# Tail of the FFN: separate SBUF row tiles for the last two batches' residual rows, loaded ahead into the finished `sums` area, with reworked output stores

A Trainium2 kernel in raw Bass, reviewed for correctness before it was run.

## The reference

~~~python
import numpy as np
import jax
import jax.numpy as jnp
def _softmax(x, axis=-1):
    return jax.nn.softmax(x, axis=axis)
def _gelu(x):
    return jax.nn.gelu(x, approximate=True)
def _silu(x):
    return jax.nn.silu(x)
def _sigmoid(x):
    return jax.nn.sigmoid(x)
def _layernorm(x, axis=-1, eps=1e-05):
    m = jnp.mean(x, axis=axis, keepdims=True)
    v = jnp.var(x, axis=axis, keepdims=True)
    return (x - m) / jnp.sqrt(v + eps)
def _scatter_add(tgt, idx, src, axis=0):
    return tgt.at[idx].add(src)
def _segment_sum(src, seg, n):
    return jax.ops.segment_sum(src, seg, n)
kernel_name = 'mk_xattn_ffn_d1_seqx_r4_6010e0'
def setup_inputs(seed: int=0):
    np.random.seed(seed)
    _w = jnp.asarray
    def _rec_inputs():
        import jax
        import jax.numpy as jnp
        _rk = jax.random.key(seed)
        x = -0.0003929 + 0.9999 * jax.random.normal(jax.random.fold_in(_rk, 1), (4, 512, 512), jnp.float32)
        _lenS = 512 - jax.random.randint(jax.random.fold_in(_rk, 7), (4,), 0, max(1, 512 // 4) + 1, jnp.int32)
        _lenS2 = 1601 - jax.random.randint(jax.random.fold_in(_rk, 8), (4,), 0, max(1, 1601 // 4) + 1, jnp.int32)
        _ctx_2048P = jax.random.normal(jax.random.fold_in(_rk, 11), (4, 16, 512), jnp.float32)
        _ctx_2048c = jax.random.dirichlet(jax.random.fold_in(_rk, 511), 0.3 * jnp.ones((16,), jnp.float32), (4, 1601))
        _ctx_2048t = jnp.einsum('bsk,bkd->bsd', _ctx_2048c, _ctx_2048P)
        _ctx_2048t = _ctx_2048t * jax.lax.rsqrt(jnp.mean(jnp.square(_ctx_2048t)) + 1e-12) * 0.953939
        ctx_2048 = -0.000514642 + 1.00011 * (_ctx_2048t + 0.3 * jax.random.normal(jax.random.fold_in(_rk, 611), (4, 1601, 512), jnp.float32))
        _validS = jnp.arange(512)[None, :] < _lenS[:, None]
        _validS2 = jnp.arange(1601)[None, :] < _lenS2[:, None]
        _causal = jnp.tril(jnp.ones((512, 512), dtype=bool))
        mask_BxS2_ik0 = jnp.where(jnp.broadcast_to(_validS2[:, :], (4, 1601)), 0, 1).astype(jnp.int32)
        return (x, ctx_2048, mask_BxS2_ik0)
    x, ctx_2048, mask_BxS2_ik0 = _rec_inputs()
    def _L0_xattn_setup():
        import jax, jax.numpy as jnp
        import numpy as np
        import math
        H = 512
        NH = 16
        HD = H // NH
        EPS_LN = 1e-05
        RES_SCALE_MAX = 0.3
        def _nan_clean(x, lim=10000.0):
            return jnp.nan_to_num(x, nan=0.0, posinf=lim, neginf=-lim)
        key = jax.random.key(seed)
        ks = jax.random.split(key, 12)
        B, S, T = (4, 512, 64)
        std = 1.0 / math.sqrt(H)
        return {'hidden_states': jax.random.normal(ks[0], (B, S, H), jnp.float32), 'audio_tokens': jax.random.normal(ks[1], (B, T, H), jnp.float32), 'attention_mask': jax.random.randint(ks[2], (B, T), 0, 2, jnp.int32), 'Wq': jax.random.normal(ks[3], (H, H), jnp.float32) * std, 'bq': jnp.zeros((H,), jnp.float32), 'Wk': jax.random.normal(ks[4], (H, H), jnp.float32) * std, 'bk': jnp.zeros((H,), jnp.float32), 'Wv': jax.random.normal(ks[5], (H, H), jnp.float32) * std, 'bv': jnp.zeros((H,), jnp.float32), 'Wo': jax.random.normal(ks[6], (H, H), jnp.float32) * std, 'bo': jnp.zeros((H,), jnp.float32), 'ln_gamma': jnp.ones((H,), jnp.float32), 'ln_beta': jnp.zeros((H,), jnp.float32), 'residual_scale': jnp.float32(0.05)}
    _L0_xattn_all = _L0_xattn_setup()
    _L0_xattn_in = {k: v for k, v in _L0_xattn_all.items() if k in ('Wq', 'bq', 'Wk', 'bk', 'Wv', 'bv', 'Wo', 'bo', 'ln_gamma', 'ln_beta', 'residual_scale')}
    del _L0_xattn_all
    def _L0_ffn_setup():
        import jax, jax.numpy as jnp
        import numpy as np
        HIDDEN = 512
        INTER = 2048
        SCALE = 64.0
        def fwht(x):
            orig_shape = x.shape
            n = orig_shape[-1]
            x = x.reshape(-1, n)
            h = 1
            while h < n:
                x = x.reshape(-1, n // (2 * h), 2, h)
                a, b = (x[:, :, 0, :], x[:, :, 1, :])
                x = jnp.stack([a + b, a - b], axis=2).reshape(-1, n)
                h *= 2
            return (x / jnp.sqrt(jnp.asarray(n, x.dtype))).reshape(orig_shape)
        key = jax.random.key(seed)
        ks = jax.random.split(key, 8)
        inp = jax.random.normal(ks[0], (4, 512, HIDDEN), dtype=jnp.float32)
        SU_ug = jnp.where(jax.random.bernoulli(ks[1], 0.5, (HIDDEN,)), 1.0, -1.0).astype(jnp.float32)
        SU_dp = jnp.where(jax.random.bernoulli(ks[2], 0.5, (INTER,)), 1.0, -1.0).astype(jnp.float32)
        Wscale_ug = jax.random.uniform(ks[3], (2 * INTER,), jnp.float32, 0.5, 1.5)
        Wscale_dp = jax.random.uniform(ks[4], (HIDDEN,), jnp.float32, 0.5, 1.5)
        W_up = jax.random.normal(ks[5], (INTER, HIDDEN), dtype=jnp.float32) * 0.02
        W_gate = jax.random.normal(ks[6], (INTER, HIDDEN), dtype=jnp.float32) * 0.02
        W_down = jax.random.normal(ks[7], (HIDDEN, INTER), dtype=jnp.float32) * 0.02
        return {'input': inp, 'SU_ug': SU_ug, 'SU_dp': SU_dp, 'Wscale_ug': Wscale_ug, 'Wscale_dp': Wscale_dp, 'W_up': W_up, 'W_gate': W_gate, 'W_down': W_down}
    _L0_ffn_all = _L0_ffn_setup()
    _L0_ffn_in = {k: v for k, v in _L0_ffn_all.items() if k in ('SU_ug', 'SU_dp', 'Wscale_ug', 'Wscale_dp', 'W_up', 'W_gate', 'W_down')}
    del _L0_ffn_all
    return {'x': x, 'ctx_2048': ctx_2048, 'mask_BxS2_ik0': mask_BxS2_ik0, 'L0_xattn_Wq': _L0_xattn_in['Wq'], 'L0_xattn_bq': _L0_xattn_in['bq'], 'L0_xattn_Wk': _L0_xattn_in['Wk'], 'L0_xattn_bk': _L0_xattn_in['bk'], 'L0_xattn_Wv': _L0_xattn_in['Wv'], 'L0_xattn_bv': _L0_xattn_in['bv'], 'L0_xattn_Wo': _L0_xattn_in['Wo'], 'L0_xattn_bo': _L0_xattn_in['bo'], 'L0_xattn_ln_gamma': _L0_xattn_in['ln_gamma'], 'L0_xattn_ln_beta': _L0_xattn_in['ln_beta'], 'L0_xattn_residual_scale': _L0_xattn_in['residual_scale'], 'L0_ffn_SU_ug': _L0_ffn_in['SU_ug'], 'L0_ffn_SU_dp': _L0_ffn_in['SU_dp'], 'L0_ffn_Wscale_ug': _L0_ffn_in['Wscale_ug'], 'L0_ffn_Wscale_dp': _L0_ffn_in['Wscale_dp'], 'L0_ffn_W_up': _L0_ffn_in['W_up'], 'L0_ffn_W_gate': _L0_ffn_in['W_gate'], 'L0_ffn_W_down': _L0_ffn_in['W_down']}
def reference(x, ctx_2048, mask_BxS2_ik0, L0_xattn_Wq, L0_xattn_bq, L0_xattn_Wk, L0_xattn_bk, L0_xattn_Wv, L0_xattn_bv, L0_xattn_Wo, L0_xattn_bo, L0_xattn_ln_gamma, L0_xattn_ln_beta, L0_xattn_residual_scale, L0_ffn_SU_ug, L0_ffn_SU_dp, L0_ffn_Wscale_ug, L0_ffn_Wscale_dp, L0_ffn_W_up, L0_ffn_W_gate, L0_ffn_W_down):
    import jax
    import jax.numpy as jnp
    def _L0_xattn_ref(hidden_states, audio_tokens, attention_mask, Wq, bq, Wk, bk, Wv, bv, Wo, bo, ln_gamma, ln_beta, residual_scale):
        import jax, jax.numpy as jnp
        import numpy as np
        import math
        H = 512
        NH = 16
        HD = H // NH
        EPS_LN = 1e-05
        RES_SCALE_MAX = 0.3
        def _nan_clean(x, lim=10000.0):
            return jnp.nan_to_num(x, nan=0.0, posinf=lim, neginf=-lim)
        B, S, _ = hidden_states.shape
        T = audio_tokens.shape[1]
        hs = _nan_clean(hidden_states).astype(jnp.float32)
        at = _nan_clean(audio_tokens).astype(jnp.float32)
        def proj(x, W, b, L):
            y = x @ W.T + b
            return y.reshape(B, L, NH, HD).transpose(0, 2, 1, 3)
        q = _nan_clean(proj(hs, Wq, bq, S))
        k = _nan_clean(proj(at, Wk, bk, T))
        v = _nan_clean(proj(at, Wv, bv, T))
        scale = max(math.sqrt(HD), 1e-08)
        scores = jnp.einsum('bhsd,bhtd->bhst', q, k) / scale
        scores = jnp.clip(scores, -50.0, 50.0)
        scores = jnp.nan_to_num(scores, nan=0.0, posinf=50.0, neginf=-50.0)
        attend = (attention_mask.astype(jnp.float32) > 0.5)[:, None, None, :]
        scores = jnp.where(attend, scores, -10000.0)
        scores = jnp.clip(scores, -50.0, 50.0)
        probs = jax.nn.softmax(scores, axis=-1)
        probs = jnp.nan_to_num(probs, nan=0.0, posinf=1.0, neginf=0.0)
        probs = probs / (probs.sum(axis=-1, keepdims=True) + 1e-08)
        ctx = jnp.einsum('bhst,bhtd->bhsd', probs, v)
        ctx = ctx.transpose(0, 2, 1, 3).reshape(B, S, H)
        delta = _nan_clean(ctx @ Wo.T + bo)
        rs = jnp.clip(residual_scale, 0.0, RES_SCALE_MAX)
        delta = rs * delta
        mu = delta.mean(axis=-1, keepdims=True)
        var = jnp.mean((delta - mu) ** 2, axis=-1, keepdims=True)
        delta = (delta - mu) / jnp.sqrt(var + EPS_LN) * ln_gamma + ln_beta
        return delta
    def _L0_ffn_ref(input, SU_ug, SU_dp, Wscale_ug, Wscale_dp, W_up, W_gate, W_down):
        import jax, jax.numpy as jnp
        import numpy as np
        HIDDEN = 512
        INTER = 2048
        SCALE = 64.0
        def fwht(x):
            orig_shape = x.shape
            n = orig_shape[-1]
            x = x.reshape(-1, n)
            h = 1
            while h < n:
                x = x.reshape(-1, n // (2 * h), 2, h)
                a, b = (x[:, :, 0, :], x[:, :, 1, :])
                x = jnp.stack([a + b, a - b], axis=2).reshape(-1, n)
                h *= 2
            return (x / jnp.sqrt(jnp.asarray(n, x.dtype))).reshape(orig_shape)
        n = SU_ug.shape[0]
        x = input.reshape(-1, n)
        x = fwht(x * SU_ug) / SCALE
        x_up = x @ W_up.T * (Wscale_ug[:INTER] * SCALE)
        x_gate = x @ W_gate.T * (Wscale_ug[INTER:] * SCALE)
        x = jax.nn.silu(x_gate) * x_up
        x = fwht(x * SU_dp) / SCALE
        x = x @ W_down.T * (Wscale_dp * SCALE)
        return x.reshape(input.shape)
    x = x + _L0_xattn_ref(_layernorm(x, axis=-1), ctx_2048, mask_BxS2_ik0, L0_xattn_Wq, L0_xattn_bq, L0_xattn_Wk, L0_xattn_bk, L0_xattn_Wv, L0_xattn_bv, L0_xattn_Wo, L0_xattn_bo, L0_xattn_ln_gamma, L0_xattn_ln_beta, L0_xattn_residual_scale)
    x = x + _L0_ffn_ref(_layernorm(x, axis=-1), L0_ffn_SU_ug, L0_ffn_SU_dp, L0_ffn_Wscale_ug, L0_ffn_Wscale_dp, L0_ffn_W_up, L0_ffn_W_gate, L0_ffn_W_down)
    return x
_drawn_inputs = setup_inputs
def setup_inputs(seed=0):
    import zlib
    import numpy as np
    out = dict(_drawn_inputs(seed))
    spreads = {'L0_xattn_bq': (0.0, 0.267),
     'L0_xattn_bk': (0.0, 0.8),
     'L0_xattn_bv': (0.0, 0.1),
     'L0_xattn_bo': (0.0, 0.1),
     'L0_xattn_ln_gamma': (1.0, 0.2),
     'L0_xattn_ln_beta': (0.0, 0.1)}
    factors = {'L0_ffn_Wscale_dp': 2.716}
    for name, (base, spread) in spreads.items():
        noise = np.random.default_rng([zlib.crc32(name.encode()), seed]).standard_normal(out[name].shape)
        drawn = base * np.exp(spread * noise) if base else spread * noise
        out[name] = jnp.asarray(drawn.astype(out[name].dtype))
    for name, factor in factors.items():
        out[name] = (out[name] * factor).astype(out[name].dtype)
    return out
~~~

## The kernel before

This version passed the check below.

Parts that the change does not touch are left out, as marked.

~~~python
import numpy as np
import concourse.bass as bass
from concourse import mybir
from contextlib import ExitStack
F32 = mybir.dt.float32
F32R = mybir.dt.float32r
I32 = mybir.dt.int32
ALU = mybir.AluOpType
ACT = mybir.ActivationFunctionType
B, S, H, T = 4, 512, 512, 1601
NH = 16
HD = H // NH
INTER = 2048
P = 128
HC = H // P
ST = S // P
TT = -(-T // P)
TLAST = T - (TT - 1) * P
TE = T + T % 2
TP = TT * P
LOW = float(np.float32(np.exp(-50.0)))
HIGH = float(np.float32(np.exp(50.0)))
EPS = 1e-5
PAIRS = B * NH // 2
class Mem:
    def __init__(self, nc, stack, prefix):
        self.nc, self.stack, self.prefix = nc, stack, prefix
    def sb(self, name, shape, dt=F32):
        return self.stack.enter_context(self.nc.sbuf_tensor(f"{self.prefix}_{name}", shape, dt))
# ... lines 30 to 36 left out
    def ps(self, name, shape, dt=F32):
        return self.stack.enter_context(self.nc.psum_tensor(f"{self.prefix}_{name}", shape, dt))
    def sem(self, name):
        return self.stack.enter_context(self.nc.semaphore(f"{self.prefix}_{name}"))
    def sems(self, name, n):
        return [self.sem(f"{name}{i}") for i in range(n)]
NORM_STEPS = ST + 11
# ... lines 44 to 89 left out
FULL = HC * S
class Room:
    SIZE = 6 * FULL * 4
    BESIDE = {"wo": 0, "ca": 4, "rb": 6, "cs": 8, "d": 4, "xt": 6, "xn": 0, "xT": 2, "xR": 4, "xs": 7}
    LAST = {"wo": 0, "xs": 0, "ca": 4, "d": 4, "cs": 6, "rb": 8, "xn": 6, "xT": 8, "xR": 6}
    def __init__(self, m, slab, banks, place, xt=None):
# ... lines 96 to 105 left out
        self.banks = banks
    def bank(self, n):
        return self.banks[n % len(self.banks)]
    def held(self, n):
        return n - len(self.banks) + 1
class Chain:
    CONSTS = 7
    BOUNCED = HC - 1
    COLS = 4 * S // P
# ... lines 115 to 158 left out
    def store_rows(self, eng, scr, r, b):
        eng.wait_ge(self.x1_done, b * ST + ST)
        eng.dma_start(scr["x1"][b], r.xt).then_inc(self.x1_stored, 16)
    def store_rotated(self, eng, scr, r, b):
        eng.wait_ge(self.xs_hi, b * HC + HC)
# ... lines 164 to 177 left out
    def signs(self, nc, act, r, b):
        for c in range(HC):
            act.wait_ge(self.t_done, b * HC + c + 1)
            nc.scalar.activation(r.xT[:, c], r.bank(c), ACT.Copy, scale=self.su[:, c:c + 1]).then_inc(self.xT_done, 1)
    def butterfly_hi(self, nc, act, r, b):
        for k in range(2):
# ... lines 184 to 187 left out
    def rotated_hi(self, nc, act, r, b):
        for c in range(HC):
            act.wait_ge(self.rot_done, b * HC + c + 1)
            if c == 0 and b < B - 1:
                act.wait_ge(self.x1_stored, b * 16 + 16)
            nc.scalar.activation(r.xs[:, 0, c], r.bank(c), ACT.Copy).then_inc(self.xs_hi, 1)
    def recips(self, nc, dve, b, c):
        dve.wait_ge(self.sum_in, (b * self.BOUNCED + c + 1) * 16)
# ... lines 196 to 214 left out
    def delta(self, nc, dve, r, b, j):
        dve.wait_ge(self.o_done, b * ST + j + 1)
        nc.vector.scalar_tensor_tensor(r.d[:, j], r.bank(j), self.rs[:, 0:1], self.bo[:], ALU.mult, ALU.add).then_inc(self.d_done, 1)
    def stats(self, nc, dve, b, j, src, src_done):
        dve.wait_ge(src_done, b * ST + j + 1)
# ... lines 220 to 263 left out
    def rotated_lo(self, nc, dve, r, b):
        for c in range(HC):
            dve.wait_ge(self.xs_hi, b * HC + c + 1)
            nc.vector.tensor_tensor(r.xs[:, 1, c], r.bank(c), r.xs[:, 0, c].bitcast(F32), ALU.subtract).then_inc(self.xs_lo, 1)
    def out_proj(self, nc, pe, r, b):
        pe.wait_ge(self.wo_in, b * 16 + 16)
        pe.wait_ge(self.c_lo, b * HC + HC)
        for j in range(ST):
            if r.held(j) > 0:
                pe.wait_ge(self.d_done, b * ST + r.held(j))
            split_product(nc, r.bank(j), lambda t, c: r.cs[:, t, c, j * P:(j + 1) * P], lambda t, c: r.wo[:, t, c]).then_inc(self.o_done, 1)
    def transposes(self, nc, pe, r, b, chunks=range(HC)):
        pe.wait_ge(self.xn_done, b * ST + ST)
# ... lines 277 to 282 left out
    def split_rotation(self, nc, pe, r, b):
        pe.wait_ge(self.fly_lo, b * HC + HC)
        for c in range(HC):
# ... lines 286 to 288 left out
            for k in range(2):
                for t in range(2):
                    last = nc.tensor.matmul(r.bank(c), r.had_r[:, c % 2 if k else 0], r.fs[:, t, pair + k],
                                            start=k == 0 and t == 0, stop=k == 1 and t == 1)
            last.then_inc(self.rot_done, 1)
    def rotation(self, nc, pe, r, b):
        pe.wait_ge(self.fly, b * 2 + 2)
        for c in range(HC):
            if r.held(c) > 0:
                pe.wait_ge(self.xs_lo, b * HC + r.held(c))
            pair = c // 2 * 2
            nc.tensor.matmul(r.bank(c), self.had[:, 0], r.xR[:, pair], start=True, stop=False)
            nc.tensor.matmul(r.bank(c), self.had[:, c % 2], r.xR[:, pair + 1], start=False, stop=True).then_inc(self.rot_done, 1)
class DownWeights:
    PARTS = 4
    AHEAD = 1
    IC = INTER // P
    FW = H // PARTS
    PER_BANK = H // FW
    OPS = 2 * (IC.bit_length() - 1) + 1
    def __init__(self, m, slab, ahead, banks, had):
        def tile(name, at, dt=F32):
            return m.at(name, [P, self.IC, self.FW], slab + at * FULL * 4, dt)[:]
        self.ahead_spare, self.ahead_fl = (m.at(n, [P, self.IC, self.FW], at)[:] for n, at in zip(("ahead_spare", "ahead_fl"), ahead))
        self.ahead_in, self.ahead_step, self.ahead_out = (m.sem(n) for n in ("ahead_in", "ahead_step", "ahead_out"))
# ... lines 314 to 363 left out
    def rotation(self, nc, pe, part):
        if part == self.AHEAD:
            pe.wait_ge(self.loaded, (part + 1) * 16)
        else:
            pe.wait_ge(self.fly, (part + 1 - (part > self.AHEAD)) * self.OPS)
        for i, bank in enumerate(self.banks):
            nc.tensor.matmul(bank, self.had[:, 0], self.fl[:, i * self.PER_BANK:(i + 1) * self.PER_BANK], start=True, stop=True).then_inc(self.turned, 1)
    def split_hi(self, nc, act, part):
        for i, bank in enumerate(self.banks):
            act.wait_ge(self.turned, part * len(self.banks) + i + 1)
            nc.scalar.activation(self.hi[:, i * self.PER_BANK:(i + 1) * self.PER_BANK], bank, ACT.Copy).then_inc(self.hi_done, 1)
    def split_lo(self, nc, dve, part):
        for i, bank in enumerate(self.banks):
            own = slice(i * self.PER_BANK, (i + 1) * self.PER_BANK)
            dve.wait_ge(self.hi_done, part * len(self.banks) + i + 1)
            nc.vector.tensor_tensor(self.lo[:, own], bank, self.hi[:, own].bitcast(F32), ALU.subtract).then_inc(self.lo_done, 1)
class Queries:
    ORDER = list(range(1, B)) + [0]
    def __init__(self, m, q, qslab, banks, chain, proj):
        self.wraw = [m.at(f"wraw{i}", [P, HC, H], qslab + i * FULL * 4)[:] for i in range(2)]
        self.targets = [proj.wk, proj.wv]
        self.q, self.banks, self.ident, self.bk = q, banks, chain.ident, proj.bk
# ... lines 386 to 391 left out
    def place(self, m, slab):
        self.targets.append(m.at("wq", [P, 2, HC, H], slab, F32R))
        self.wraw.append(m.at("wraw2", [P, HC, H], slab + 2 * FULL * 4)[:])
        self.xT = m.at("qxT", [P, 2, HC, S], slab + 2 * FULL * 4, F32R)[:]
        self.xt = [m.at(f"qxt{i}", [P, ST, H], slab + (4 + i) * FULL * 4)[:] for i in range(2)]
    def load_weights(self, sp, io, i):
        sp.dma_start(self.wraw[i], io[("wkT", "wvT", "wqT")[i]].rearrange("(c p) n -> p c n", p=P)).then_inc(self.w_in[i], 16)
# ... lines 399 to 401 left out
    def load_rows(self, sp, io, i):
        at_least(sp, self.t_done, (i - 1) * HC)
        sp.dma_start(self.xt[i % 2], io["x"][self.ORDER[i]].rearrange("(n p) h -> p n h", p=P)).then_inc(self.x_in[i % 2], 16)
    def store(self, sp, scr, i):
        sp.wait_ge(self.hi, (i + 1) * HC)
        sp.wait_ge(self.lo, (i + 1) * HC)
        sp.dma_start(scr["q"][self.ORDER[i]], self.q[:].bitcast(F32)).then_inc(self.stored, 16)
    def weights_hi(self, nc, act, i):
        act.wait_ge(self.w_in[i], 16)
# ... lines 411 to 467 left out
GC = 2
PIECE = 2
FROM = list(range(0, TT - 1, PIECE))
NP = len(FROM)
END = FROM[1:] + [TT]
WIDTH = [min(e * P, TE) - t * P for t, e in zip(FROM, END)]
WMAX = max(WIDTH)
assert NP % 2 == 0
MASKED = -1e30
class Projections:
    def __init__(self, m):
        self.slab = m.slab("slab", 7 * FULL * 4)
        self.wk, self.wv = (m.at(n, [P, 2, HC, H], self.slab + i * 2 * FULL * 4, F32R) for i, n in enumerate(("wk", "wv")))
        widths = [max(WIDTH[i::2]) for i in range(2)]
        self.raw = m.at("raw", [P, HC, WMAX], self.slab + 4 * FULL * 4)
        place = self.slab + 4 * FULL * 4 + HC * WMAX * 4
        self.cs = [m.at(f"cs{i}", [P, 2, HC, widths[i]], place + 2 * HC * sum(widths[:i]) * 4, F32R) for i in range(2)]
        assert place + 2 * HC * sum(widths) * 4 <= self.slab + 7 * FULL * 4
        self.bk = m.sb("bk", [P, HC])
        self.maski, self.mbias = m.sb("maski", [P, B, TT], I32), m.sb("mbias", [P, B, TT])
# ... lines 488 to 504 left out
def context(nc, io, scr, proj, chain, hand):
    STEPS = HC * TT
    PAIRS_B = 2 * STEPS
    NSC = 3
    BUFS = (3, 4)
    QP = TT // 2
    SUMS = 2 * QP + 1
    SCALE = 1.0 / float(np.sqrt(HD))
    TURN = (None, 0, 2, 3)
    with ExitStack() as stack:
# ... lines 515 to 519 left out
        ones = m.sb("ones", [P, HD])
        qslab = m.slab("qslab", 2 * FULL * 4)
        q = m.at("q", [P, 2, HC, S], qslab, F32R)
        sc = [m.ps(f"sc{i}", [P, 2, S]) for i in range(NSC)]
# ... lines 524 to 526 left out
        VT = H * 4
# ... lines 528 to 530 left out
        HEADS = 2 * S * 4
# ... lines 532 to 536 left out
        qu.place(m, slab)
        wraw, ws = m.at("wraw", [P, HC, H], slab + 4 * FULL * 4)[:], m.at("ws", [P, 2, HC, H], slab, F32R)[:]
        ugw, ugs = m.at("ugw", [P, 2, HC, GC * P], slab + 5 * FULL * 4)[:], m.at("ugs", [P, 2, 2, HC, GC * P], slab + 2 * FULL * 4, F32R)[:]
        pads, q_in = m.sem("pads"), m.sems("q_in", 2)
        mask_in, mask_done = m.sem("mask_in"), m.sem("mask_done")
# ... lines 542 to 549 left out
        STORES = 2
        def sums_until(g, j):
            return g * SUMS + 2 * j + 2 + (1 if j >= QP - 2 else 0)
        SINGLE = 2 * QP - 2
# ... lines 554 to 559 left out
        with nc.Block() as block:
# ... lines 561 to 669 left out
            def _(act):
# ... lines 671 to 719 left out
                def exp(b, n):
                    N = b * PAIRS_B + n
# ... lines 722 to 809 left out
            def _(dve):
# ... lines 811 to 852 left out
                def clips(b):
                    for n in range(PAIRS_B):
                        N = b * PAIRS_B + n
# ... lines 856 to 947 left out
            def _(pe):
# ... lines 949 to 991 left out
                def values(b, i):
                    c, t = divmod(i, TT)
                    r = rows_of(t)
                    N = b * PAIRS_B + 2 * i
# ... lines 996 to 1013 left out
                def single(b, c):
                    N = (b * STEPS + (c + 1) * TT - 1) * 2
# ... lines 1016 to 1080 left out
class Handover:
    def __init__(self, m, slab):
        self.xs = [m.at(f"xs{i}", [P, 2, HC, S], slab + i * 2 * FULL * 4, F32R) for i in range(2)]
        self.xs1_at, self.ugs_at = slab + 2 * FULL * 4, slab + 4 * FULL * 4
        self.ugs = m.at("ugs0", [P, 2, 2, HC, GC * P], slab + 4 * FULL * 4, F32R)
        self.wds = m.at("wds0", [P, GC, 2, H], slab + 6 * FULL * 4, F32R)
        self.scale, self.signs = m.sb("scale", [P, 2, INTER // P]), m.sb("signs", [P, INTER // P])
        self.xs_in, self.ug_in, self.wd_in = m.sems("xs_in", 2), m.sem("ug0_in"), m.sem("wd_in0")
# ... lines 1089 to 1099 left out
class Sums:
    A11, A12, A22, S1, S2, S3, S4 = range(7)
    ORDER = (1, 5, 6, 2, 7, 3, 4)
    LEFT = {1: A11, 2: A12, 3: S4, 4: A22, 5: S1, 6: S2, 7: S3}
    BANK = {1: 0, 6: 0, 7: 0, 4: 0, 5: 1, 3: 1, 2: 2}
    STEPS = 4
    def __init__(self, m, at):
        self.a, self.whole = (m.at(n, [P, 2, 2, len(self.ORDER), 2, P], at, dt)[:] for n, dt in (("a", F32R), ("a_whole", F32)))
        self.step = m.sem("s_step")
        self.raw_in, self.hi_done, self.lo_done = (m.sems("s_" + n, 2) for n in ("raw_in", "hi_done", "lo_done"))
# ... lines 1110 to 1134 left out
class Turned:
    SPLIT = (1, 3, 2, 4)
    def __init__(self, m, name, pair, over, at):
        self.x1, self.x2 = pair
        self.over = m.at(f"{name}_over", [P, 2, HC, S], over)[:]
        (self.thi, self.tlo), (self.spare, self.sums) = (
            [m.at(f"{name}_{kind}{z}", [P, 3, 2, S], at + z * 3 * FULL * 2, dt)[:] for z in range(2)] for kind, dt in (("t", F32R), ("whole", F32)))
        self.step, self.hi_done, self.lo_done = (m.sem(f"{name}_{n}") for n in ("step", "hi_done", "lo_done"))
    def place(self, n, t):
# ... lines 1144 to 1146 left out
    def right(self, product, t):
        n = {5: 1, 6: 2, 7: 3, 4: 4}
        if product in n:
            return self.place(n[product], t)
        return {1: self.x1[:, t, 0:2], 2: self.x1[:, t, 2:4], 3: self.x2[:, t, 2:4]}[product]
    def add(self, nc, dve, k):
        x1, x2 = (x.bitcast(F32) for x in (self.x1, self.x2))
        x11, t1, t2, t3, t4 = self.spare[:, 0], self.whole(1), self.whole(2), self.whole(3), self.whole(4)
        out, a, b, alu, needs = (
            (x11, x1[:, 0, 0:2], x1[:, 1, 0:2], ALU.add, 0),
            (t3, x2[:, 0, 0:2], x2[:, 1, 0:2], ALU.add, 0),
            (t2, x2[:, 0, 2:4], x2[:, 1, 2:4], ALU.add, 0),
            (t1, t3, x11, ALU.subtract, 2),
            (t3, t2, t3, ALU.subtract, 4),
            (t2, t2, t1, ALU.subtract, 5),
            (t4, x1[:, 0, 2:4], t2, ALU.subtract, 6),
            (t4, t4, x1[:, 1, 2:4], ALU.add, 7))[k]
        at_least(dve, self.step, needs)
        nc.vector.tensor_tensor(out, a, b, alu).then_inc(self.step, 1)
    def split_hi(self, nc, act, n):
        act.wait_ge(self.step, {1: 4, 2: 6, 3: 5, 4: 8}[n])
        nc.scalar.activation(self.place(n, 0), self.whole(n), ACT.Copy).then_inc(self.hi_done, 1)
    def split_lo(self, nc, dve, n):
        dve.wait_ge(self.hi_done, self.SPLIT.index(n) + 1)
        nc.vector.tensor_tensor(self.place(n, 1), self.whole(n), self.place(n, 0).bitcast(F32), ALU.subtract).then_inc(self.lo_done, 1)
def ffn(nc, io, scr, out, chain, hand):
    GR = INTER // (GC * P)
    UN = B * GC
    PAIRS = B // 2
    SU = (GR - 1) * PAIRS
    PARTS = 7
    ROWS = 2 * ST
    HELD = 4
    with ExitStack() as stack:
        m = Mem(nc, stack, "ff")
        LAST = B - 1
        slab = m.slab("slab", 5 * FULL * 4)
        x1 = [m.sb(f"x1_{i}", [P, ST, H]) for i in range(2)]
        up = [m.ps(f"up{i}", [P, S]) for i in range(2)]
        gp = [m.ps(f"gp{i}", [P, S]) for i in range(2)]
        yp = [m.ps(f"yp{i}", [P, H]) for i in range(ST)]
        part_banks = [[gp[1], yp[2], yp[3]], [up[0], gp[0], up[1]]]
        row_banks = [yp[2], yp[3], yp[0], yp[1]]
        xs2 = m.sb("xs2", [P, 2, HC, S], F32R)[:]
        turned_at = m.slab("turned", 3 * FULL * 4)
        work_at = m.slab("work", 2 * FULL * 4)
        sums_at = m.slab("sums", 2 * 2 * PARTS * 2 * P * 4)
        HALF = FULL * 2
        xt = m.at("xt", [P, ST, H], turned_at + HALF)[:]
        room = Room(m, slab, [up[1][:], gp[1][:]], Room.LAST, xt)
        xs = [x[:] for x in hand.xs] + [xs2, room.xs]
        silu = [m.at(f"silu{i}", [P, S], work_at + i * S * 4) for i in range(2)]
        hf = [m.at(f"hf{i}", [P, S], work_at + (2 + i) * S * 4) for i in range(2)]
        hs = [m.at(f"hs{i}", [P, 2, S], work_at + (2 + i) * 2 * S * 4, F32R) for i in range(2)]
        held, weighed, last_held, last_weighed = ([m.at(f"{name}{i}", [P, 2, S], at + i * 2 * S * 4, dt) for i in range(HELD)] for name, at, dt in (
            ("held", work_at, F32R), ("weighed", work_at, F32), ("last_held", turned_at, F32R), ("last_weighed", turned_at, F32)))
        ugs, wds, scale = hand.ugs, hand.wds, hand.scale
        over = hand.ugs_at
        gates = [m.at(f"gates{i}", [P, S], over + i * S * 4) for i in range(HELD)]
        kept = [m.at(f"kept{i}", [P, S], over + (HELD + i) * S * 4) for i in range(3)]
        sums = Sums(m, sums_at)
        turned = [Turned(m, f"t{n}", xs[2 * n:2 * n + 2], over_x, at) for n, (over_x, at) in enumerate(((hand.xs1_at, turned_at), (slab, slab + 4 * HALF)))]
        (gate_done, silu_done, hf_done, h_hi, h_lo, down_done, y_read, rows_out, out_stored, part_done, copied, summed) = (m.sem(n) for n in (
            "gate_done", "silu_done", "hf_done", "h_hi", "h_lo", "down_done", "y_read", "rows_out", "out_stored", "part_done", "copied", "summed"))
        last_out, wd_in, scaled = m.sem("last_out"), m.sem("wd_in"), m.sem("scaled")
        xs_in, x1_in = hand.xs_in + m.sems("xs_in", 1), m.sems("x1_in", 2)
        assert sums_at <= chain.ob_at
        KEYS = ((0, 0), (1, 1), (0, 1), (1, 0))
        BATCHES = list(range(B)) + [2 * (n % PAIRS) + z for n in range(SU) for z in (1, 0)]
        def buffer(u):
            return 1 if u in (1, UN - 1) else 0
        def own_held(n):
            return last_held if n == SU - 1 else held
        def own_weighed(n):
            return last_weighed if n == SU - 1 else weighed
        def group_of(n):
            return 1 + n // PAIRS
        def parts(n, w, product):
            return (2 * n + 1 - w) * PARTS + Sums.ORDER.index(product) + 1
        def three(n, w, k):
            return (2 * n + 1 - w) * 3 + k
        def units(n, k=HELD):
            return UN + n * HELD + k
        def rows(n, k=ROWS):
            return B * ST + n * ROWS + k
        def downs(n, k=ROWS):
            return UN + n * ROWS + k
        with nc.Block() as block:
            @block.sync
            def _(sp):
                def load_rows(b):
                    sp.dma_start(x1[b % 2][:], scr["x1"][b]).then_inc(x1_in[b % 2], 16)
                sp.wait_ge(chain.wo_in, B * 16)
                load_rows(0)
                sp.dma_start(xs[2].bitcast(F32), scr["xs"][2].rearrange("t p c s -> p t c s")).then_inc(xs_in[2], 16)
                load_rows(1)
                for s, b in enumerate(BATCHES):
                    later = [x for x in BATCHES[s + 1:] if x % 2 == b % 2]
                    if s < len(BATCHES) - B:
                        sp.wait_ge(y_read, (s + 1) * ST)
                        sp.dma_start(scr["x1"][b], x1[b % 2][:]).then_inc(rows_out, 16)
                        if s == 0:
                            sp.wait_ge(chain.x1_done, B * ST)
                            sp.dma_start(scr["x1"][LAST], xt).then_inc(last_out, 16)
                            sp.wait_ge(last_out, 16)
                        sp.wait_ge(rows_out, (s + 1) * 16)
                    else:
                        for j in range(ST):
                            sp.wait_ge(y_read, s * ST + j + 1)
                            sp.dma_start(out[b, j * P:(j + 1) * P], x1[b % 2][:, j]).then_inc(out_stored, 16)
                        if later:
                            sp.wait_ge(out_stored, (s - len(BATCHES) + B + 1) * ST * 16)
                    if later:
                        load_rows(later[0])
                sp.wait_ge(out_stored, B * ST * 16)
            @block.gpsimd
            def _(pool):
                def load_down(g):
                    pool.dma_start(wds[:].bitcast(F32), scr["wd"][:, g * GC:(g + 1) * GC]).then_inc(wd_in, 16)
                chain.load_heads(pool, scr, room, LAST)
                chain.load_rows(pool, io, room, LAST)
                chain.load_wo(pool, scr, room, LAST)
                pool.wait_ge(chain.c_done, B * HC)
                sums.load(pool, io, 1, 1)
                sums.load(pool, io, 1, 0)
                pool.wait_ge(down_done, UN)
                load_down(1)
                for g in range(2, GR):
                    n = (g - 1) * PAIRS - 1
                    pool.wait_ge(part_done, parts(n, 1, 4))
                    sums.load(pool, io, g, 1)
                    pool.wait_ge(part_done, parts(n, 0, 4))
                    sums.load(pool, io, g, 0)
                    pool.wait_ge(down_done, downs(n))
                    load_down(g)
            @block.scalar
            def _(act):
                def beside(u):
                    if u == 1:
                        chain.front_hi(nc, act, room, LAST)
                        turned[0].split_hi(nc, act, 1)
                    elif u == 2:
                        chain.root(nc, act, LAST, 0)
                    elif u == 3:
                        chain.root(nc, act, LAST, 1)
                    elif u == 5:
                        chain.signs(nc, act, room, LAST)
                        sums.split_hi(nc, act, 1, 1)
                        chain.rotated_hi(nc, act, room, LAST)
                        act.wait_ge(last_out, 16)
                        act.wait_ge(chain.xn_done, B * ST)
                        for n in Turned.SPLIT[1:]:
                            turned[0].split_hi(nc, act, n)
                        sums.split_hi(nc, act, 1, 0)
                def unit(u):
                    act.wait_ge(gate_done, u + 1)
                    at_least(act, hf_done, u - 1)
                    nc.scalar.activation(silu[u % 2][:], gp[buffer(u)][:], ACT.Silu, scale=scale[:, 1, u % GC:u % GC + 1]).then_inc(silu_done, 1)
# ... lines 1305 to 1308 left out
                def copy(n, w, k):
                    product = (1, 5, 6)[k]
                    act.wait_ge(hf_done, max(UN, units(n - 1, k + 1)))
                    if w == 0:
                        act.wait_ge(silu_done, units(n, k + 1))
                    act.wait_ge(part_done, parts(n, w, product))
                    nc.scalar.activation(kept[k][:], part_banks[w][Sums.BANK[product]][:], ACT.Copy).then_inc(copied, 1)
                def gate(n):
                    for k in range(2 if n else 0, 3):
                        copy(n, 1, k)
                    for k, (src, need, value) in enumerate((
                            (kept[0], summed, three(n, 1, 1)), (kept[1], summed, three(n, 1, 2)),
                            (kept[2], summed, three(n, 1, 3)), (part_banks[1][0], part_done, parts(n, 1, 4)))):
                        col = group_of(n) * GC + KEYS[k][0]
                        act.wait_ge(need, value)
                        nc.scalar.activation(gates[k][:], src[:], ACT.Silu, scale=scale[:, 1, col:col + 1]).then_inc(silu_done, 1)
                def upper(n):
                    for k in range(3):
                        copy(n, 0, k)
                    if n == 0:
                        for k in (2, 4):
                            turned[1].split_hi(nc, act, k)
                    for k in range(HELD):
                        if n + 1 < SU and k >= 2:
                            copy(n + 1, 1, k - 2)
                        act.wait_ge(hf_done, units(n, k + 1))
                        nc.scalar.activation(own_held(n)[k][:, 0], own_weighed(n)[k][:, 1], ACT.Copy).then_inc(h_hi, 1)
                chain.warm_up(nc, act, ACT.Silu)
                act.wait_ge(hand.wd_in, 48)
                for u in range(UN):
                    unit(u)
                for n in range(SU):
                    gate(n)
                    if n == 0:
                        for k in (1, 3):
                            turned[1].split_hi(nc, act, k)
                    elif n % PAIRS == 0:
                        sums.split_hi(nc, act, group_of(n), 0)
                    elif n < SU - 1:
                        sums.split_hi(nc, act, group_of(n) + 1, 1)
                    upper(n)
            @block.vector
            def _(dve):
                def accumulate(s):
                    b = BATCHES[s]
                    if s < B:
                        dve.wait_ge(down_done, (s + 1) * GC)
                    dve.wait_ge(x1_in[b % 2], (1 + sum(x % 2 == b % 2 for x in BATCHES[:s])) * 16)
                    for j in range(ST):
                        bank = yp[j]
                        if s >= B:
                            k = (s - B) % 2 * ST + j
                            bank = row_banks[k % len(row_banks)]
                            dve.wait_ge(down_done, downs((s - B) // 2, k + 1))
                        nc.vector.tensor_tensor(x1[b % 2][:, j], bank[:], x1[b % 2][:, j], ALU.add).then_inc(y_read, 1)
                def beside(u):
                    if u == 0:
                        for k in range(S // P):
                            chain.last_recips(nc, dve, LAST, k)
                        for b in range(2):
                            dve.wait_ge(xs_in[b], 16)
                        for k in range(2):
                            turned[0].add(nc, dve, k)
                    elif u == 1:
                        chain.normalise(nc, dve, room, LAST)
                        chain.front_lo(nc, dve, room, LAST)
                    elif u == 2:
                        chain.first_moments(nc, dve, room, LAST, rows=True)
                        chain.scaled(nc, dve, room, LAST)
                    elif u == 3:
                        chain.residual_sum(nc, dve, room, LAST)
                        chain.residual_moments(nc, dve, room, LAST)
                        dve.wait_ge(gate_done, 2 * GC)
                        for k in range(6, 8):
                            turned[0].add(nc, dve, k)
                    elif u == 4:
                        chain.normed(nc, dve, room, LAST)
                        dve.wait_ge(xs_in[2], 16)
                        turned[1].add(nc, dve, 0)
                    elif u == 5:
                        sums.add(nc, dve, 1, 1)
                        chain.butterfly(nc, dve, room, LAST)
                        turned[0].split_lo(nc, dve, 1)
                        sums.add(nc, dve, 1, 0)
                        chain.rotated_lo(nc, dve, room, LAST)
                        sums.split_lo(nc, dve, 1, 1)
                        for n in Turned.SPLIT[1:]:
                            turned[0].split_lo(nc, dve, n)
                def unit(u):
                    if u == 0:
                        beside(0)
                    dve.wait_ge(silu_done, u + 1)
                    at_least(dve, h_hi, u - 1)
                    nc.vector.scalar_tensor_tensor(hf[u % 2][:], up[buffer(u)][:], scale[:, 0, u % GC:u % GC + 1],
                                                   silu[u % 2][:], ALU.mult, ALU.mult).then_inc(hf_done, 1)
                    dve.wait_ge(h_hi, u + 1)
                    nc.vector.tensor_tensor(hs[u % 2][:, 1], hf[u % 2][:], hs[u % 2][:, 0].bitcast(F32), ALU.subtract).then_inc(h_lo, 1)
                    if u == 0:
                        for k in range(2, 6):
                            turned[0].add(nc, dve, k)
# ... lines 1409 to 1416 left out
                def sum_of(n, w, k):
                    product = (2, 7, 3)[k]
                    dve.wait_ge(part_done, parts(n, w, product))
                    dve.wait_ge(copied, three(n, w, k + 1))
                    nc.vector.tensor_tensor(kept[k][:], part_banks[w][Sums.BANK[product]][:], kept[k][:], ALU.add).then_inc(summed, 1)
                def weigh(n, k):
                    src, need, value = ((kept[k], summed, three(n, 0, k + 1)) if k < 3 else (part_banks[0][0], part_done, parts(n, 0, 4)))
                    col = group_of(n) * GC + KEYS[k][0]
                    dve.wait_ge(need, value)
                    dve.wait_ge(silu_done, units(n, k + 1))
                    if k == 0:
                        dve.wait_ge(down_done, downs(n - 1 if n < SU - 1 else n - 2))
                    nc.vector.scalar_tensor_tensor(own_weighed(n)[k][:, 1], src[:], scale[:, 0, col:col + 1], gates[k][:],
                                                   ALU.mult, ALU.mult).then_inc(hf_done, 1)
# ... lines 1431 to 1451 left out
                def downs_of(n):
                    g = group_of(n + 1)
                    if n + 1 < SU and (n + 1) % PAIRS == 0:
                        sums.add(nc, dve, g, 0)
                    accumulate(B + 2 * n)
                    if n + 1 < SU and (n + 1) % PAIRS == 0:
                        sums.split_lo(nc, dve, g, 0)
                    if n + 2 < SU and (n + 1) % PAIRS:
                        sums.add(nc, dve, g + 1, 1)
                    accumulate(B + 2 * n + 1)
                    if n + 2 < SU and (n + 1) % PAIRS:
                        sums.split_lo(nc, dve, g + 1, 1)
                dve.wait_ge(hand.wd_in, 48)
# ... lines 1465 to 1480 left out
                turned[1].split_lo(nc, dve, 4)
                for n in range(1, SU - 1):
                    gate(n)
                    downs_of(n - 1)
                    upper(n)
                gate(SU - 1)
                upper(SU - 1)
                downs_of(SU - 2)
                downs_of(SU - 1)
            @block.tensor
            def _(pe):
# ... lines 1492 to 1505 left out
                def down(u):
# ... lines 1507 to 1509 left out
                    if i == 0:
                        at_least(pe, y_read, b * ST)
                    pe.wait_ge(h_lo, u + 1)
                    for j in range(ST):
# ... lines 1514 to 1516 left out
                def products(n, w):
                    tu = turned[n % PAIRS]
                    pe.wait_ge(sums.lo_done[w], group_of(n))
                    for product in Sums.ORDER:
                        bank = part_banks[w][Sums.BANK[product]]
                        if product == 1:
                            if w == 0:
# ... lines 1524 to 1528 left out
                        if product == 5 and w == 0:
                            pe.wait_ge(y_read, rows(n - 1, 6 if n else 7) if n < SU - 1 else rows(n - 2, 6))
                        if product == 2 and w == 0 and n == 0:
                            pe.wait_ge(y_read, B * ST)
                        if product == 2 and w and n == 0:
                            pe.wait_ge(hf_done, UN)
# ... lines 1535 to 1538 left out
                        if product == 4:
                            pe.wait_ge(summed, three(n, w, 2))
                        split_product(nc, bank[:], lambda t, c: sums.at(w, t, Sums.LEFT[product])[:, c], lambda t, c: tu.right(product, t)[:, c],
                                      chunks=2, first=product in (1, 5, 2), resumed=product in (6, 7, 4, 3)).then_inc(part_done, 1)
                def row_tiles(n):
                    pe.wait_ge(wd_in, group_of(n) * 16)
                    at_least(pe, y_read, rows(n - 1))
                    for k in range(ROWS):
                        z, j = 1 - k // ST, k % ST
                        if j == 0:
                            pe.wait_ge(h_lo, units(n, 3 if z else 4))
                        if k >= len(row_banks):
                            pe.wait_ge(y_read, rows(n, k - len(row_banks) + 1))
                        for inner in range(GC):
                            own = own_held(n)[KEYS.index((inner, z))]
                            last = split_product(nc, row_banks[k % len(row_banks)][:], lambda t, c: own[:, t, j * P:(j + 1) * P],
                                                 lambda t, c: wds[:, inner, t], chunks=1, first=inner == 0, final=inner == GC - 1)
                        last.then_inc(down_done, 1)
# ... lines 1557 to 1579 left out
                products(0, 0)
                for n in range(1, SU - 1):
                    products(n, 1)
                    row_tiles(n - 1)
                    products(n, 0)
                products(SU - 1, 1)
                products(SU - 1, 0)
                pe.wait_ge(summed, three(SU - 1, 0, 3))
                row_tiles(SU - 2)
                row_tiles(SU - 1)
def build(nc, io, out):
    def scratch(name, shape, dt=F32):
        return nc.dram_tensor(f"scr_{name}", shape, dt).ap()
    scr = {
# ... lines 1594 to 1597 left out
        "wo": scratch("wo", [P, 2, HC, H]),
        "x1": scratch("x1", [B, P, ST, H]),
        "xs": scratch("xs", [B, 2, P, HC, S]),
        "wd": scratch("wd", [P, INTER // P, 2, H]),
# ... lines 1602 to 1616 left out
def kernel(**inputs):
# ... lines 1618 to 1638 left out
    io = {k[3:]: nc.dram_tensor(k, v.shape, mybir.dt.from_np(v.dtype), kind="ExternalInput").ap()
          for k, v in arrays.items()}
    out = nc.dram_tensor("out", (B, S, H), F32, kind="ExternalOutput").ap()
# ... lines 1642 to 1645 left out
~~~

## The change

The last pair of batches used to reuse `x1[0]` and `x1[1]`, so its residual rows could be fetched only after the previous pair's output had been stored. The change lays two `end_rows` tiles over the `sums` slab, which is free once the last Strassen-style product has been taken. The sync engine waits for that product and fetches both row blocks early, on the existing `x1_in` semaphores. `rows_tile(s)` directs the final accumulations and stores to the new tiles, so the store-then-load round trip leaves the tail.

~~~diff
--- before.py
+++ after.py
@@ -1204,16 +1204,19 @@
         over = hand.ugs_at
         gates = [m.at(f"gates{i}", [P, S], over + i * S * 4) for i in range(HELD)]
         kept = [m.at(f"kept{i}", [P, S], over + (HELD + i) * S * 4) for i in range(3)]
         sums = Sums(m, sums_at)
+        end_rows = [m.at(f"end_rows{i}", [P, ST, H], sums_at + i * FULL * 4) for i in range(2)]
         turned = [Turned(m, f"t{n}", xs[2 * n:2 * n + 2], over_x, at) for n, (over_x, at) in enumerate(((hand.xs1_at, turned_at), (slab, slab + 4 * HALF)))]
         (gate_done, silu_done, hf_done, h_hi, h_lo, down_done, y_read, rows_out, out_stored, part_done, copied, summed) = (m.sem(n) for n in (
             "gate_done", "silu_done", "hf_done", "h_hi", "h_lo", "down_done", "y_read", "rows_out", "out_stored", "part_done", "copied", "summed"))
         last_out, wd_in, scaled = m.sem("last_out"), m.sem("wd_in"), m.sem("scaled")
         xs_in, x1_in = hand.xs_in + m.sems("xs_in", 1), m.sems("x1_in", 2)
         assert sums_at <= chain.ob_at
         KEYS = ((0, 0), (1, 1), (0, 1), (1, 0))
         BATCHES = list(range(B)) + [2 * (n % PAIRS) + z for n in range(SU) for z in (1, 0)]
+        def rows_tile(s):
+            return (end_rows if s >= len(BATCHES) - 2 else x1)[BATCHES[s] % 2]
         def buffer(u):
             return 1 if u in (1, UN - 1) else 0
         def own_held(n):
             return last_held if n == SU - 1 else held
@@ -1250,14 +1253,16 @@
                             sp.dma_start(scr["x1"][LAST], xt).then_inc(last_out, 16)
                             sp.wait_ge(last_out, 16)
                         sp.wait_ge(rows_out, (s + 1) * 16)
                     else:
+                        if s == len(BATCHES) - B:
+                            sp.wait_ge(part_done, parts(SU - 1, 0, Sums.ORDER[-1]))
+                            for e in (s + 2, s + 3):
+                                sp.dma_start(rows_tile(e)[:], scr["x1"][BATCHES[e]]).then_inc(x1_in[BATCHES[e] % 2], 16)
                         for j in range(ST):
                             sp.wait_ge(y_read, s * ST + j + 1)
-                            sp.dma_start(out[b, j * P:(j + 1) * P], x1[b % 2][:, j]).then_inc(out_stored, 16)
-                        if later:
-                            sp.wait_ge(out_stored, (s - len(BATCHES) + B + 1) * ST * 16)
-                    if later:
+                            sp.dma_start(out[b, j * P:(j + 1) * P], rows_tile(s)[:, j]).then_inc(out_stored, 16)
+                    if later and s < len(BATCHES) - B:
                         load_rows(later[0])
                 sp.wait_ge(out_stored, B * ST * 16)
             @block.gpsimd
             def _(pool):
@@ -1359,9 +1364,9 @@
                         if s >= B:
                             k = (s - B) % 2 * ST + j
                             bank = row_banks[k % len(row_banks)]
                             dve.wait_ge(down_done, downs((s - B) // 2, k + 1))
-                        nc.vector.tensor_tensor(x1[b % 2][:, j], bank[:], x1[b % 2][:, j], ALU.add).then_inc(y_read, 1)
+                        nc.vector.tensor_tensor(rows_tile(s)[:, j], bank[:], rows_tile(s)[:, j], ALU.add).then_inc(y_read, 1)
                 def beside(u):
                     if u == 0:
                         for k in range(S // P):
                             chain.last_recips(nc, dve, LAST, k)
~~~

## The check

The check is the build for the chip, then a run in the instruction-level simulator with its race detector on. The run must end, and the outputs must be finite and agree with the reference within bounds. The ways it can end:

A. it passes
B. a data race: two accesses to the same memory (SBUF, PSUM or DRAM) that nothing orders, a PSUM bank conflict among them
C. a semaphore race: a wait that different increments can meet, or an increment or clear that is not ordered with a wait and can change what the wait sees
D. deadlock or hang: instructions wait on each other for ever, whether the build finds the cycle, the simulator stops, or the run times out
E. NaN or inf turns up in an output or on the way
F. wrong values: finite, but they differ from the reference by more than the check allows
G. a read of memory that was never written or still holds another tile's data, or an access out of bounds
H. the build refuses the kernel: no space, an operand or instruction that the hardware rules do not allow, or a check of the builder such as low-precision accumulation
I. the chip stops the program with an error

## The review, before the run

**Numbers.** `GR`=8, `UN`=8, `PAIRS`=2, `SU`=14. `BATCHES` has 32 entries and ends 1, 0, 3, 2 at s=28..31. `rows_tile` returns `end_rows[1]` for s=30 and `end_rows[0]` for s=31, and `x1` for every earlier step.

**Space.** `sums` takes 2·2·7·2·128·4 = 28672 bytes per partition. The two `end_rows` tiles take 16384, so they fit. `end_rows[1]` covers bytes 8192..16384 and crosses from the w=0 half into the w=1 half at 14336. Both halves must therefore be dead.

**Overwriting `sums`.** `parts(SU - 1, 0, Sums.ORDER[-1])` is 27·7+7 = 196, the final value of `part_done`. PE runs `products(13, 1)` and then `products(13, 0)`, so all reads of both halves have ended. The writers are ordered before them through `sums.lo_done`. The last pool load is g=7, and no later `sums.add` or split is issued: the guards exclude n=13 on ACT and n=12, 13 in `downs_of`. Safe.

**DRAM.** `scr["x1"][3]` and `scr["x1"][2]` are last stored at s=26 and s=27. SP waits `rows_out` after each store, before s=28. Safe.

**Stores.** Each waits its own `y_read` value. `out_stored` is now awaited only at its full total, 256. `x1` is not loaded again after s=27, so dropping the intermediate waits is safe.

**Deadlock.** Reaching `part_done` 196 needs `y_read` 110 at product 5, which falls within s=27. The rows for s=27 were loaded long before. PE runs `products(13, 0)` before `row_tiles(12)`, so SP's new wait does not depend on SP's later work. No cycle.

**Total loads.** Each `x1_in` semaphore receives one initial load, 14 in the loop and one new one: 16 loads, or 256. `accumulate(30)` and `accumulate(31)` wait for 256. The totals agree.

**Least trusted: ordering between loads 15 and 16 on each `x1_in`.** Load 15 for odd batches is issued at s=26 (`load_rows(1)`), and for even batches at s=27 (`load_rows(0)`). Its consumers are `accumulate(28)` and `accumulate(29)`, which wait `x1_in[...] >= 240`. Load 16 is issued at s=28 on the same semaphores, after only the wait on `part_done`.

Before the change, load 16 followed `out_stored`. That followed `y_read`, which followed DVE's wait for 240, so load 15 was known to be complete.

Now nothing does that for load 15 of the even batches. DVE runs `gate(13)`, `upper(13)`, `downs_of(12)`. `upper(13)` itself needs `part_done` 196 for its fourth `weigh`, and `accumulate(28)` needs `down_done` from `row_tiles(12)`, which PE issues after `products(13, 0)`. The wait for 240 therefore always comes after the event that releases load 16. SP never waits `x1_in` either.

Two DMAs with +16 each can thus be outstanding on a semaphore standing at 224. The wait for 240 can be met by load 16 alone, or by a mix of both, while `x1[0]` is still being filled. The Trainium skill's DMA page says that completion is not FIFO per issuing engine and asks for one semaphore per in-flight slot. Issuing both from SP is therefore no defence.

Several PE products lie between the two loads, so load 15 will probably have landed in simulated time and the values would come out right. A detector that follows ordering rather than timing should still object. Elsewhere this code gives some concurrent loads separate semaphores (`x1_in` by parity, `xs_in`). Two further semaphores for `end_rows`, or an SP wait for 240 on both before the loads, would close it.

**Numerics and layout.** The `[P, ST, H]` shape matches `x1`, and the arithmetic is unchanged.

Chances: A 15%, B 8%, C 72%, D 1%, E 1%, F 1%, G 1%, H 1%, I 0%.

Forecast: C

## The result

The version failed with a semaphore race.

~~~text
SemaphoreRace: DVE (I-14906) waits for semaphore $228 ff_x1_in0 >= 240, which can be met by SP (I-13000) (incremented it to 240) and also by SP (I-13003) (incremented it to 256): on hardware the wait may pass after either.
~~~

## The repair

A later version passed the same check. Against the failing version:

~~~diff
--- before.py
+++ after.py
@@ -1204,19 +1204,19 @@
         over = hand.ugs_at
         gates = [m.at(f"gates{i}", [P, S], over + i * S * 4) for i in range(HELD)]
         kept = [m.at(f"kept{i}", [P, S], over + (HELD + i) * S * 4) for i in range(3)]
         sums = Sums(m, sums_at)
         end_rows = [m.at(f"end_rows{i}", [P, ST, H], sums_at + i * FULL * 4) for i in range(2)]
         turned = [Turned(m, f"t{n}", xs[2 * n:2 * n + 2], over_x, at) for n, (over_x, at) in enumerate(((hand.xs1_at, turned_at), (slab, slab + 4 * HALF)))]
         (gate_done, silu_done, hf_done, h_hi, h_lo, down_done, y_read, rows_out, out_stored, part_done, copied, summed) = (m.sem(n) for n in (
             "gate_done", "silu_done", "hf_done", "h_hi", "h_lo", "down_done", "y_read", "rows_out", "out_stored", "part_done", "copied", "summed"))
         last_out, wd_in, scaled = m.sem("last_out"), m.sem("wd_in"), m.sem("scaled")
-        xs_in, x1_in = hand.xs_in + m.sems("xs_in", 1), m.sems("x1_in", 2)
+        xs_in, x1_in, end_in = hand.xs_in + m.sems("xs_in", 1), m.sems("x1_in", 2), m.sems("end_in", 2)
         assert sums_at <= chain.ob_at
         KEYS = ((0, 0), (1, 1), (0, 1), (1, 0))
         BATCHES = list(range(B)) + [2 * (n % PAIRS) + z for n in range(SU) for z in (1, 0)]
         def rows_tile(s):
             return (end_rows if s >= len(BATCHES) - 2 else x1)[BATCHES[s] % 2]
         def buffer(u):
             return 1 if u in (1, UN - 1) else 0
         def own_held(n):
             return last_held if n == SU - 1 else held
@@ -1251,19 +1251,19 @@
                         if s == 0:
                             sp.wait_ge(chain.x1_done, B * ST)
                             sp.dma_start(scr["x1"][LAST], xt).then_inc(last_out, 16)
                             sp.wait_ge(last_out, 16)
                         sp.wait_ge(rows_out, (s + 1) * 16)
                     else:
                         if s == len(BATCHES) - B:
                             sp.wait_ge(part_done, parts(SU - 1, 0, Sums.ORDER[-1]))
                             for e in (s + 2, s + 3):
-                                sp.dma_start(rows_tile(e)[:], scr["x1"][BATCHES[e]]).then_inc(x1_in[BATCHES[e] % 2], 16)
+                                sp.dma_start(rows_tile(e)[:], scr["x1"][BATCHES[e]]).then_inc(end_in[BATCHES[e] % 2], 16)
                         for j in range(ST):
                             sp.wait_ge(y_read, s * ST + j + 1)
                             sp.dma_start(out[b, j * P:(j + 1) * P], rows_tile(s)[:, j]).then_inc(out_stored, 16)
                     if later and s < len(BATCHES) - B:
                         load_rows(later[0])
                 sp.wait_ge(out_stored, B * ST * 16)
             @block.gpsimd
             def _(pool):
                 def load_down(g):
@@ -1352,19 +1352,22 @@
                     elif n < SU - 1:
                         sums.split_hi(nc, act, group_of(n) + 1, 1)
                     upper(n)
             @block.vector
             def _(dve):
                 def accumulate(s):
                     b = BATCHES[s]
                     if s < B:
                         dve.wait_ge(down_done, (s + 1) * GC)
-                    dve.wait_ge(x1_in[b % 2], (1 + sum(x % 2 == b % 2 for x in BATCHES[:s])) * 16)
+                    if s >= len(BATCHES) - 2:
+                        dve.wait_ge(end_in[b % 2], 16)
+                    else:
+                        dve.wait_ge(x1_in[b % 2], (1 + sum(x % 2 == b % 2 for x in BATCHES[:s])) * 16)
                     for j in range(ST):
                         bank = yp[j]
                         if s >= B:
                             k = (s - B) % 2 * ST + j
                             bank = row_banks[k % len(row_banks)]
                             dve.wait_ge(down_done, downs((s - B) // 2, k + 1))
                         nc.vector.tensor_tensor(rows_tile(s)[:, j], bank[:], rows_tile(s)[:, j], ALU.add).then_inc(y_read, 1)
                 def beside(u):
                     if u == 0:
@@ -1541,25 +1544,23 @@
                             pe.wait_ge(tu.lo_done, {5: 1, 7: 2, 6: 3, 4: 4}[product])
                         if product in (6, 7):
                             pe.wait_ge(copied, three(n, w, {6: 1, 7: 3}[product]))
                         if product == 4:
                             pe.wait_ge(summed, three(n, w, 2))
                         split_product(nc, bank[:], lambda t, c: sums.at(w, t, Sums.LEFT[product])[:, c], lambda t, c: tu.right(product, t)[:, c],
                                       chunks=2, first=product in (1, 5, 2), resumed=product in (6, 7, 4, 3)).then_inc(part_done, 1)
                 def row_tiles(n):
                     pe.wait_ge(wd_in, group_of(n) * 16)
-                    at_least(pe, y_read, rows(n - 1))
                     for k in range(ROWS):
                         z, j = 1 - k // ST, k % ST
                         if j == 0:
                             pe.wait_ge(h_lo, units(n, 3 if z else 4))
-                        if k >= len(row_banks):
-                            pe.wait_ge(y_read, rows(n, k - len(row_banks) + 1))
+                        pe.wait_ge(y_read, rows(n, k - len(row_banks) + 1))
                         for inner in range(GC):
                             own = own_held(n)[KEYS.index((inner, z))]
                             last = split_product(nc, row_banks[k % len(row_banks)][:], lambda t, c: own[:, t, j * P:(j + 1) * P],
                                                  lambda t, c: wds[:, inner, t], chunks=1, first=inner == 0, final=inner == GC - 1)
                         last.then_inc(down_done, 1)
                 assert UN == 8
                 gate_up(0)
                 gate_up(1)
                 down(0)
~~~

## Which parts matter

Each of these was run through the same check:

- the repair without its part at lines 1550 to 1550 (from `at_least(pe, y_read, rows(n - 1))`) of the failing version: passed the check
- the repair without its part at lines 1361 to 1361 (from `dve.wait_ge(x1_in[b % 2], (1 + sum(x % 2 == b % 2 for x in BATCHES[:s]`) of the failing version: deadlocked ("DeadlockException: Deadlock detected! / simulate(): machine quiescent with 40 timeline(s) still parked — deadlock: /   core 0 I-13021: parked on SemWait { wait: SyncWait { sync_type: semaphore, id: 218, ant_name: Some("ff_y_read"), wait_mode: sem_ge_imm, wait_value: Some(121), wait_reg: None }, receive_overhead_ns: 0 }")
- the repair without its part at lines 1555 to 1556 (from `if k >= len(row_banks):`) of the failing version: failed with a data race ("PsumBankConflict: PSUM bank conflict (core 0): DVE READ(ff_yp2) and the earlier PE WRITE(ff_yp2) both use PSUM bank 6, partitions 0-31, and nothing orders them: the earlier instruction is PE instruction #8609 and engine DVE is only synchronized with PE instructions through #8590. Two engines may not access one 2048-byte PSUM bank within the same 32-partition quadrant at the same time, reads included and whether or not their bytes overlap (here partitions 0-127 on PE and 0-127 on DVE): the bank is one single-ported RAM per partition and the hardware does ")
- only the part of the repair at lines 1213 to 1213 (from `xs_in, x1_in = hand.xs_in + m.sems("xs_in", 1), m.sems("x1_in", 2)`) of the failing version: failed with a semaphore race, as before
- only the part of the repair at lines 1550 to 1550 (from `at_least(pe, y_read, rows(n - 1))`) of the failing version: failed with a semaphore race, as before
- only the part of the repair at lines 1555 to 1556 (from `if k >= len(row_banks):`) of the failing version: failed with a semaphore race, as before

## Why

**The fault.** `x1_in` holds one counting semaphore per batch parity. The change lets two loads be outstanding on the same semaphore. The lines responsible are the early loads, `sp.dma_start(rows_tile(e)[:], scr["x1"][BATCHES[e]]).then_inc(x1_in[BATCHES[e] % 2], 16)`, which no longer stand behind the `out_stored` wait that used to precede `load_rows(later[0])` in the tail.

**The count.** `SU` is 14 and `BATCHES` has 32 entries, ending 1, 0, 3, 2. The even semaphore gets one increment from `load_rows(0)` before the loop and 14 from steps 0 to 27, which makes 15 loads, or 240. The last of these is the `load_rows(0)` at s=27, which fills `x1[0]`. At s=28 SP adds the load for e=31 (batch 2), which raises `x1_in[0]` to 256.

`accumulate(29)` handles batch 0. Fourteen even batches stand before it, so it waits for (1+14)·16 = 240. This is the wait in the message. By the count, I-13000 is the s=27 load and I-13003 the load for e=31.

**What is missing.** Between those two loads SP waits only `part_done`, at 196. That value says PE has finished its products and nothing about the load into `x1[0]`. DVE reaches its wait for 240 only after `upper(SU - 1)`, so load 16 may already be running by then. Increments from load 16 can then stand in for increments that load 15 still owes.

**Before the change.** The next even load followed `out_stored`, whose stores follow `y_read`, which DVE raises only after its own wait for 240. Load 15 was therefore complete before load 16 was issued. In the steps before s=28, SP's wait on `y_read` still gives that order.

The odd semaphore has the same arithmetic: `accumulate(28)` waits 240, and e=30 adds the sixteenth increment. The message names only `ff_x1_in0`, and why that one came up first is not settled.

**The repair.** Three pieces work together: `end_in` is created, the early loads increment `end_in`, and `accumulate` waits `end_in[b % 2]` at 16 for the last two steps. `x1_in` then stops at 240 and each `end_in` receives exactly one load, so no wait on these semaphores can be met by a later load's increments. This is a cure and does not merely quiet the check.

- Creating `end_in` alone (line 1213) still failed with the semaphore race.
- Without the new wait at line 1361, the run deadlocked. DVE reaches `accumulate(30)` and waits for 256 on `x1_in[1]`, which stays at 240. Further on in the output loop, SP waits for `y_read` 30·4+1 = 121, the value in the message, which `accumulate(30)` would have raised.

**Unrelated lines.** The edits in `row_tiles` at 1550 and 1555–1556 do not touch this fault. Each alone left the semaphore race, and the repair without the removal at 1550 passed. With the head wait on `rows(n - 1)` = 16+8n kept, the per-tile waits for k below 4 ask at most 16+8n. That passing run is thus equivalent to the failing version plus the semaphore pieces.

The removal at 1550 depends on the other edit. Removing the head wait without making the loop wait unconditional gave the PSUM bank conflict on `ff_yp2`, the first of `row_banks`.

**Not settled.** The semaphore pieces exactly by themselves were not run, nor was the increment line alone. An SP wait for 240 on both `x1_in` before the early loads was also not run. The failing run stopped at the report, so its output values are not shown.

## On a chip

It could do harm on a chip: DVE could pass the wait while `x1[0]` is still being filled and add stale rows into the output. The Trainium skill's DMA page says that completion is not in order per issuing engine, and reports stale partitions on trn2 when two DMAs in flight shared one semaphore. How often the s=27 load would still be in flight here is not shown.

## The review in hindsight

The review named the fault, the two semaphores and the letter. The deciding step was to compare what ordered load 16 before the change and after it ("Before the change, load 16 followed `out_stored`", then "Now nothing does that"), and then to count 15 loads against the wait for 240. It also proposed separate semaphores for `end_rows`, which is the repair that passed.

One supporting argument is weak. "`accumulate(28)` needs `down_done` from `row_tiles(12)`" does not place the wait for 240 after the release of load 16, because in `accumulate` the `x1_in` wait stands before the loop with the `down_done` wait. The other argument, that `upper(13)` needs `part_done` 196, carries the conclusion.

Its findings on space, reuse of the `sums` area and deadlock agree with the repaired version, which keeps the same tiles and the same `part_done` wait and passed.

## What to carry to other kernels

When a load is moved earlier, find the wait that used to hold it back and ask what else that wait ordered. Here a wait on stores also guaranteed that the previous load on the same semaphore had been consumed. A count that adds up at the end is not enough: for each wait, check that no later DMA can supply its increments, and where one can, give the later load its own semaphore or let the issuer wait for the earlier count before it. Move the increment and its wait together: moving the increment without the wait deadlocked here.
